# A change to a kernel

A Trainium2 kernel in raw Bass. Each change is traced through the code before it is run; then its result is given, and at the end why.

## The inputs

From the reference program:

~~~python
kernel_name = 'mk_flamingo_gated_d2_seqx_r4_d90d05'
~~~

The reference program's inputs, by name, type and shape:

~~~text
x: float32 [16, 256, 256]
ctx_1024: float32 [16, 256, 256]
g_xattn: float32 [2]
g_ffn: float32 [2]
L0_xattn_Wq_w: float32 [256, 256]
L0_xattn_Wq_b: float32 [256]
L0_xattn_Wk_w: float32 [256, 256]
L0_xattn_Wk_b: float32 [256]
L0_xattn_Wv_w: float32 [256, 256]
L0_xattn_Wv_b: float32 [256]
L0_xattn_Wo_w: float32 [256, 256]
L0_xattn_Wo_b: float32 [256]
L0_xattn_pos_emb: float32 [16, 64]
L0_ffn_gate_w: float32 [8, 256]
L0_ffn_gate_b: float32 [8]
L0_ffn_w1: float32 [8, 512, 256]
L0_ffn_b1: float32 [8, 512]
L0_ffn_w3: float32 [8, 512, 256]
L0_ffn_b3: float32 [8, 512]
L0_ffn_w2: float32 [8, 256, 256]
L0_ffn_b2: float32 [8, 256]
L0_ffn_sw1: float32 [512, 256]
L0_ffn_sb1: float32 [512]
L0_ffn_sw3: float32 [512, 256]
L0_ffn_sb3: float32 [512]
L0_ffn_sw2: float32 [256, 256]
L0_ffn_sb2: float32 [256]
L1_xattn_w_q: float32 [256, 256]
L1_xattn_b_q: float32 [256]
L1_xattn_w_kv: float32 [256, 512]
L1_xattn_b_kv: float32 [512]
L1_xattn_w_out: float32 [256, 256]
L1_xattn_b_out: float32 [256]
L1_ffn_Wq: float32 [256, 256]
L1_ffn_bq: float32 [256]
L1_ffn_Wk: float32 [256, 256]
L1_ffn_bk: float32 [256]
L1_ffn_Wv: float32 [256, 256]
L1_ffn_bv: float32 [256]
L1_ffn_Wp: float32 [256, 256]
L1_ffn_bp: float32 [256]
L1_ffn_Wr: float32 [15, 256]
L1_ffn_br: float32 [15]
L1_ffn_Ws: float32 [2, 256]
L1_ffn_bs: float32 [2]
L1_ffn_temperature: float32 [16, 1, 1]
L1_ffn_query_embedding: float32 [16, 1, 16]
~~~

## The kernel

This version passes the check below. Parts that the changes do not touch are left out, as marked.

~~~python
from contextlib import ExitStack
from itertools import chain
import concourse.bass as bass
from concourse import mybir
F32 = mybir.dt.float32
BF16 = mybir.dt.bfloat16
F16 = mybir.dt.float16
I16 = mybir.dt.int16
U32 = mybir.dt.uint32
ALU = mybir.AluOpType
ACT = mybir.ActivationFunctionType
AX = mybir.AxisListType
P = 128
D = 256
S = 256
B = 16
H = 16
HD = D // H
HB = 2 * HD
HG = P // HD
NC = D // P
NT = S // P
E = 8
NE = E + 1
F = 256
NPOS = 64
EPS = 1e-5
ALPHA = 1.702
LIMIT = 7.0
FLOOR = 2.0 ** -16 - 0.5
SCALE = 64.0
RESET = -1e9
INV_SQRT_HD = HD ** -0.5
MOVES = (32, 16, 8, 4, 2, 1)
TOP = 3
NG = H + 1
RING = 6
STACKS = tuple(a + b for a in ("k_", "q_") for b in ("first", "second", "stack_psum", "stack"))
ATT = ("qT_psum", "k_psum", "v_psum", "v_ready", "q_psum") + STACKS + (
             "scores", "max_ready", "maxT_psum", "maxT_ready", "scoresT", "pT_ready", "pv_done",
       "oH_ready", "heads_psum", "o_ready", "oT_psum", "oT_ready", "y_done")
LN = ("loads", "var_ready", "rstd_ready", "xn_ready", "xT_psum", "xT_ready")
GROUP_LOADS = ("first_loads", "second_loads", "third_loads")
SEMS = (["loads", *GROUP_LOADS, "stores", "transposed", "first", "evacuated", "consts", "step", "pool_step", "dve_core", "dve_side"]
        + ["core_" + n for n in LN + STACKS + (
            "ctxT_psum", "ctxT_ready", "k_psum", "v_psum", "v_ready", "q_psum", "q_ready",
            "offset_psum", "offset_ready", "scores", "scores_copied", "gates", "c", "shift", "shift_copied", "masks",
            "rises", "rest", "table", "moved", "slope", "steps", "partial", "z_ready", "exp", "pT_psum",
            "pT_ready", "pv_done", "o_ready")]
        + ["tail_" + n for n in ("ctxT_psum", "ctxT_ready", "heads_psum", "o_ready", "oT_psum", "oT_ready", "y_done")]
        + ["ffn_" + n for n in LN[1:] + (
            "x_first", "x_second", "logits", "max_ready", "exp", "cw_ready", "cwT_psum", "cwT_ready", "init", "h1_done",
            "h3_done", "h1_ready", "u_ready", "g_ready", "tanh", "a_ready", "y_done", "acc")]
        + ["cross_" + n for n in LN[1:] + ATT]
        + ["gated_" + n for n in LN[1:] + ATT + ("norm_ready", "rnorm_ready", "q_done", "logits", "glog", "gexp",
                                                 "x_ready")])
PHASES = [0.5] * (H + 1) + [1.4] * (H + 1)
PIECE_TIMES = [4] * (4 + 2 * NE) + [2] * 2 + [6] * 4 + PHASES + [5] * 3 + [3.5] * 7 + PHASES + [4] * 4
PER_BATCH = {
    "loads": 64, "stores": 32, "core_loads": 64, "core_var_ready": 1, "core_rstd_ready": 1, "core_xn_ready": 2,
    "core_xT_psum": 1, "core_xT_ready": 1, "core_k_first": 2, "core_k_second": 2, "core_k_stack_psum": 4,
    "core_k_stack": 4, "core_q_first": 2, "core_q_second": 2, "core_q_stack_psum": 4, "core_q_stack": 4,
    "core_ctxT_psum": 1, "core_ctxT_ready": 1, "core_k_psum": 1, "core_v_psum": 1, "core_v_ready": 1,
    "core_q_psum": 1, "core_q_ready": 2, "core_offset_psum": 1, "core_offset_ready": 1, "tail_ctxT_psum": 1,
    "tail_ctxT_ready": 1, "tail_heads_psum": 2, "tail_o_ready": 2, "tail_oT_psum": 1, "tail_oT_ready": 1,
    "tail_y_done": 1, "ffn_var_ready": 1, "ffn_rstd_ready": 1, "ffn_xn_ready": 2, "ffn_xT_psum": 1,
    "ffn_xT_ready": 1, "ffn_x_first": 2, "ffn_x_second": 2, "ffn_logits": 1, "ffn_max_ready": 1, "ffn_exp": 2,
    "ffn_cw_ready": 1, "ffn_cwT_psum": 1, "ffn_cwT_ready": 1, "ffn_init": 2, "ffn_h1_done": 18, "ffn_h3_done": 18,
    "ffn_h1_ready": 36, "ffn_u_ready": 36, "ffn_g_ready": 9, "ffn_tanh": 9, "ffn_a_ready": 9, "ffn_y_done": 9,
    "ffn_acc": 18, "cross_var_ready": 1, "cross_rstd_ready": 1, "cross_xn_ready": 2, "cross_xT_psum": 1,
    "cross_xT_ready": 1, "cross_k_psum": 1, "cross_v_psum": 1, "cross_v_ready": 1, "cross_q_psum": 1,
    "cross_k_first": 2, "cross_k_second": 2, "cross_k_stack_psum": 4, "cross_k_stack": 4, "cross_q_first": 2,
    "cross_q_second": 2, "cross_q_stack_psum": 4, "cross_q_stack": 4, "cross_scores": 16, "cross_max_ready": 9,
    "cross_maxT_psum": 1, "cross_maxT_ready": 1, "cross_scoresT": 16, "cross_pT_ready": 16, "cross_pv_done": 4,
    "cross_oH_ready": 4, "cross_heads_psum": 2, "cross_o_ready": 2, "cross_oT_psum": 1, "cross_oT_ready": 1,
    "cross_y_done": 1, "gated_var_ready": 1, "gated_rstd_ready": 1, "gated_xn_ready": 2, "gated_xT_psum": 1,
    "gated_xT_ready": 1, "gated_qT_psum": 1, "gated_k_psum": 1, "gated_v_psum": 1, "gated_v_ready": 1,
    "gated_q_psum": 1, "gated_k_first": 2, "gated_k_second": 2, "gated_k_stack_psum": 4, "gated_k_stack": 4,
    "gated_q_first": 2, "gated_q_second": 2, "gated_q_stack_psum": 4, "gated_q_stack": 4, "gated_scores": 16,
    "gated_max_ready": 9, "gated_maxT_psum": 1, "gated_maxT_ready": 1, "gated_scoresT": 16, "gated_pT_ready": 16,
    "gated_pv_done": 4, "gated_oH_ready": 4, "gated_heads_psum": 2, "gated_o_ready": 2, "gated_oT_psum": 1,
    "gated_oT_ready": 1, "gated_y_done": 1, "gated_norm_ready": 1, "gated_rnorm_ready": 1, "gated_q_done": 1,
    "gated_logits": 1, "gated_glog": 1, "gated_gexp": 1, "gated_x_ready": 1,
}
LAG = 3
PIECES = [0] * H
for at in range(len(PIECE_TIMES)):
    PIECES[int((sum(PIECE_TIMES[:at]) + PIECE_TIMES[at] / 2) * H / sum(PIECE_TIMES))] += 1
FIRST = [(2 * n + 1) // 3 for n in PIECES]
AHEAD = [1, 1, 0, 1, 1, 2] + [1] * (H - 6)
G = B * H
SLOTS = G + H + LAG
def side_pieces(s):
    return (PIECES[(s - LAG) % H], FIRST[(s - LAG) % H]) if s >= H + LAG else (0, 0)
def ahead_pieces(s):
    return AHEAD[s % H] if s >= 5 and s < G + 5 else 0
def raised_by(b):
    return {name: b * n for name, n in PER_BATCH.items()}
class Kernel:
    pass
class Norm:
    pass
class Attention:
    def __init__(self, wq, wk, wv, wo, bq, bk, bv, tbo):
        self.wq, self.wk, self.wv, self.wo = wq, wk, wv, wo
        self.bq, self.bk, self.bv, self.tbo = bq, bk, bv, tbo
def zero(nc, k):
    nc.gpsimd.sem_clear(range(k.sem[SEMS[0]].num, k.sem[SEMS[-1]].num + 1))
    nc.all_engine_barrier()
def stepper(eng, sem):
    count = [0]
    def step(ins, wait=True):
        count[0] += 1
        ins.then_inc(sem, 1)
        if wait:
            eng.wait_ge(sem, count[0])
        return count[0]
    return step
def transpose_weights(nc, k, groups, small_loads=()):
    sem = k.sem
    blocks, after = [], {}
    for g, group in enumerate(groups):
        after[len(blocks)] = g
        for _, destinations, view in group:
            blocks += [(dst, view) for dst in destinations]
    with nc.Block() as block:
        @block.sync
        def _(sp):
            n = 0
            for g, group in enumerate(groups):
                for src, destinations, _ in group:
                    rows = len(destinations)
                    sp.dma_start(k.stage[:, n:n + rows, :], src.rearrange("(r p) n -> p r n", p=P))\
                        .then_inc(sem[GROUP_LOADS[g]], 16)
                    n += rows
            for dst, src in small_loads:
                sp.dma_start(dst, src).then_inc(sem["loads"], 16)
            if small_loads:
                sp.wait_ge(sem["loads"], 16 * len(small_loads))
        @block.tensor
        def _(pe):
            for n in range(len(blocks)):
                if n in after:
                    pe.wait_ge(sem[GROUP_LOADS[after[n]]], 16 * len(groups[after[n]]))
                if n >= 8:
                    pe.wait_ge(sem["evacuated"], n - 7)
                for c in range(NC):
                    last = nc.tensor.transpose(k.bank[n % 8][:, c * P:(c + 1) * P],
                                               k.stage[:, n, c * P:(c + 1) * P], k.ident[:])
                last.then_inc(sem["transposed"], 1)
        def source(n):
            src = k.bank[n % 8][:, 0:D].rearrange("p (c r) -> p c r", c=NC)
            return src.rearrange("p c (j t) -> p c t j", t=2) if blocks[n][1] == "parity" else src
        @block.scalar
        def _(act):
            for n, (dst, view) in enumerate(blocks):
                if view == "parity":
                    act.wait_ge(sem["transposed"], n + 1)
                    nc.scalar.activation(dst[0], source(n), ACT.Copy, scale=SCALE).then_inc(sem["first"], 1)
        @block.vector
        def _(dve):
            firsts = 0
            for n, (dst, view) in enumerate(blocks):
                src = source(n)
                if view == "parity":
                    firsts += 1
                    dve.wait_ge(sem["first"], firsts)
                    for par in range(2):
                        last = nc.vector.scalar_tensor_tensor(dst[1][:, :, par, :], src[:, :, par, :], SCALE,
# ... lines 170 to 173 left out
                if view == "half":
                    nc.vector.tensor_scalar(dst, src, 0.5, None, ALU.mult).then_inc(sem["evacuated"], 1)
                else:
                    nc.vector.tensor_copy(dst, src).then_inc(sem["evacuated"], 1)
    zero(nc, k)
def norm_vector(nc, k, dve, step, n, p, at):
    sem = k.sem
    for t in range(NT):
        step(nc.vector.bn_stats(n.stats[:, t, :], n.x[:, t, :]))
        step(nc.vector.bn_aggr(n.mean_var[:, t, :], n.stats[:, t, :]))
    nc.vector.tensor_scalar(n.var[:], n.mean_var[:, :, 1], EPS, None, ALU.add).then_inc(sem[p + "var_ready"], 1)
    dve.wait_ge(sem[p + "rstd_ready"], at[p + "rstd_ready"] + 1)
    for t in range(NT):
        nc.vector.tensor_scalar(n.xn[:, t, :], n.x[:, t, :], n.mean_var[:, t, 0:1], n.rstd[:, t:t + 1],
                                ALU.subtract, ALU.mult).then_inc(sem[p + "xn_ready"], 1)
def norm_pool(nc, k, pool, n, p, at):
    pool.wait_ge(k.sem[p + "var_ready"], at[p + "var_ready"] + 1)
    nc.gpsimd.tensor_tensor(n.rstd[:], n.var[:], k.neghalf[:, 0:NT], ALU.pow)\
        .then_inc(k.sem[p + "rstd_ready"], 1)
def transpose_tokens(nc, k, bank, src):
    for c in range(NC):
        for t in range(NT):
            last = nc.tensor.transpose(bank[:, c * S + t * P:c * S + (t + 1) * P],
                                       src[:, t, c * P:(c + 1) * P], k.ident[:])
    return last
def whole(tile):
    return tile[:, :, :].rearrange("p a b -> p (a b)")
def feature_projection(nc, w, src, bank):
    for g in range(NC):
        for c in range(NC):
            last = nc.tensor.matmul(bank[:, g * S:(g + 1) * S], w[:, c, g * P:(g + 1) * P], src[:, c, :],
                                    start=(c == 0), stop=(c == NC - 1))
    return last
def token_projection(nc, w, src, bank):
    for t in range(NT):
        for c in range(NC):
            last = nc.tensor.matmul(bank[:, t * D:(t + 1) * D], src[:, c, t * P:(t + 1) * P], w[:, c, :],
                                    start=(c == 0), stop=(c == NC - 1))
    return last
def first_part(nc, bank, bias, parts, signal):
    for g in range(NC):
        src = bank[:, g * S:(g + 1) * S]
        if bias is None:
            ins = nc.scalar.activation(parts[:, 0, g, :], src, ACT.Copy)
        else:
            ins = nc.scalar.activation(parts[:, 0, g, :], src, ACT.Identity, bias=bias[:, g:g + 1])
        ins.then_inc(signal, 1)
def second_part(nc, bank, bias, parts, signal):
    for g in range(NC):
        src = bank[:, g * S:(g + 1) * S]
        nc.vector.scalar_tensor_tensor(parts[:, 1, g, :], src, 0.0 if bias is None else bias[:, g:g + 1],
                                       parts[:, 0, g, :], ALU.add, ALU.subtract).then_inc(signal, 1)
def stack_pair(nc, k, order, parts, m, bank):
    r = slice(HB * m, HB * (m + 1))
    for c in range(NC):
        for n in range(2):
            last = nc.tensor.matmul(bank[:, c * S:(c + 1) * S], k.select[r, order, n, :], parts[r, n, c, :],
                                    start=(n == 0), stop=(n == 1))
    return last
def copy_stacks(nc, act, m, bank, stack, done, signal, before):
    act.wait_ge(done, before + m + 1)
    nc.scalar.activation(stack[:, m::P // HB, :], bank[:].rearrange("p (c s) -> p c s", c=NC), ACT.Copy)\
        .then_inc(signal, 1)
def stack_of(h):
    pair = h % HG // 2
    return h // HG * (P // HB) + pair, slice(64 * (h % 2), 64 * (h % 2 + 1))
def scores(nc, h, queries, keys, bank):
    n, r = stack_of(h)
    for t in range(NT):
        last = nc.tensor.matmul(bank[:, t * S:(t + 1) * S], queries[r, n, t * P:(t + 1) * P], keys[r, n, :],
                                start=True, stop=True)
    return last
def out_rows(h):
    return slice(32 * (h % 4), 32 * (h % 4 + 1)), h // 4
def weigh_four(nc, v, width, pT, g, bank, group):
    for c in range(NT):
        for h in range(4 * g, 4 * g + 4):
            rows, _ = out_rows(h)
            last = nc.tensor.matmul(bank[rows, group * S:(group + 1) * S], v[:, c, h * width:h * width + 32],
                                    pT[h % len(pT)][:, c, :], start=(c == 0), stop=(c == NT - 1),
                                    tile_position=(0, 32 * (h % 4)))
    return last
def heads_to_tokens(nc, k, t, bank, src):
    for g in range(H // 4):
        last = nc.tensor.transpose(bank[:, g * P:(g + 1) * P], src[:, g, t * P:(t + 1) * P], k.ident[:])
    return last
def ahead_tensor(nc, k, pe, b):
    at = raised_by(b)
# ... lines 262 to 281 left out
    for t in range(NT):
        for g in range(NC):
            last = nc.tensor.matmul(bank[:, t * H + g * HG:t * H + (g + 1) * HG],
                                    k.core_qT[:, g, t * P:(t + 1) * P], k.first[:], start=True, stop=True)
    last.then_inc(sem["core_offset_psum"], 1)
    yield
# ... lines 288 to 300 left out
def core_tensor(nc, k, pe, side, ahead):
    sem = k.sem
    def raw(g):
        b, h = divmod(g, H)
        if g >= 1:
            pe.wait_ge(sem["core_scores_copied"], (NT + 1) * g)
        if h < HG and h % 2 == 0:
            pe.wait_ge(sem["core_k_stack"], P // HB * b + h // 2 + 1)
            pe.wait_ge(sem["core_q_stack"], P // HB * b + h // 2 + 1)
        scores(nc, h, k.core_queries, k.core_keys, k.bank[0]).then_inc(sem["core_scores"], 1)
    def table(g):
        if g >= 1:
            pe.wait_ge(sem["core_slope"], g)
        n, r = stack_of(g % H)
        for t in range(NT):
            last = nc.tensor.matmul(k.bank[1][:, t * S:(t + 1) * S], k.core_queries[r, n, t * P:(t + 1) * P],
                                    k.table[r, :], start=True, stop=True)
        last.then_inc(sem["core_table"], 1)
    def values(n):
        pe.wait_ge(sem["core_pT_ready"], 4 * n + 4)
        if n % (H // 4) == 0:
            pe.wait_ge(sem["core_v_ready"], n // (H // 4) + 1)
        weigh_four(nc, k.core_v, HD, k.core_pT, n % (H // 4), k.bank[3], 0).then_inc(sem["core_pv_done"], 1)
    raw(0)
    table(0)
    raw(1)
    for s in range(SLOTS):
        pieces, first = side_pieces(s)
        if 6 <= s < G + 3 and s % 4 == 2:
            values((s - 6) // 4)
        for _ in range(first):
            next(side)
        g = s - 2
        if 0 <= g < G:
            pe.wait_ge(sem["core_exp"], NT * (g + 1))
            if g >= 1:
                pe.wait_ge(sem["core_pT_ready"], g)
            if g >= 4 and g % 4 == 0:
                pe.wait_ge(sem["core_o_ready"], g // 4)
            transpose_tokens(nc, k, k.bank[3], k.core_prob).then_inc(sem["core_pT_psum"], 1)
        if s + 2 < G:
            raw(s + 2)
        for _ in range(pieces - first):
            next(side)
        if s + 1 < G:
            table(s + 1)
        for _ in range(ahead_pieces(s)):
            next(ahead, None)
def ahead_scalar(nc, k, act, b):
    at = raised_by(b)
    sem = k.sem
    bank = k.bank[2]
    act.wait_ge(sem["core_ctxT_psum"], at["core_ctxT_psum"] + 1)
    nc.scalar.activation(whole(k.core_ctxT), bank[:], ACT.Copy).then_inc(sem["core_ctxT_ready"], 1)
    yield
    yield
    act.wait_ge(sem["core_xT_psum"], at["core_xT_psum"] + 1)
    nc.scalar.activation(whole(k.core_norm.xT), bank[:], ACT.Copy).then_inc(sem["core_xT_ready"], 1)
    yield
    act.wait_ge(sem["core_k_psum"], at["core_k_psum"] + 1)
    first_part(nc, bank, k.bk_cope, k.core_k_parts, sem["core_k_first"])
    yield
    act.wait_ge(sem["core_q_psum"], at["core_q_psum"] + 1)
    for g in range(NC):
        nc.scalar.activation(k.core_qT[:, g, :], bank[:, g * S:(g + 1) * S], ACT.Identity,
                             bias=k.bq_cope[:, g:g + 1]).then_inc(sem["core_q_ready"], 1)
    first_part(nc, bank, k.bq_cope, k.core_q_parts, sem["core_q_first"])
    yield
    act.wait_ge(sem["core_offset_psum"], at["core_offset_psum"] + 1)
    nc.scalar.activation(k.core_offset[:, b % 2, :], bank[:, 0:NT * H], ACT.Copy)\
        .then_inc(sem["core_offset_ready"], 1)
    yield
    for m in range(P // HB):
        if b >= 1:
            act.wait_ge(sem["core_table"], H * (b - 1) + HG + 2 * m + 2)
        copy_stacks(nc, act, m, bank, k.core_keys, sem["core_k_stack_psum"], sem["core_k_stack"],
                    at["core_k_stack_psum"])
        yield
        copy_stacks(nc, act, m, bank, k.core_queries, sem["core_q_stack_psum"], sem["core_q_stack"],
                    at["core_q_stack_psum"])
        yield
    yield
    yield
def core_scalar(nc, k, act, side, ahead):
    sem = k.sem
    def gates(g):
        act.wait_ge(sem["core_scores"], g + 1)
        if g >= 1:
            act.wait_ge(sem["core_c"], g)
            act.wait_ge(sem["core_gates"], g)
        gate = k.gate[:, :, 0:S]
        nc.scalar.activation(gate, k.bank[0][:].rearrange("p (t s) -> p t s", t=NT), ACT.Tanh,
                             scale=-0.5 * INV_SQRT_HD).then_inc(sem["core_scores_copied"], 1)
        act.wait_ge(sem["core_scores_copied"], (NT + 1) * g + 1)
        nc.scalar.activation(gate, gate, ACT.Identity, scale=0.5, bias=k.half[:]).then_inc(sem["core_gates"], 1)
    def keep_scores(g):
        b, h = divmod(g, H)
        if g >= 3:
            act.wait_ge(sem["core_partial"], g - 2)
        for t in range(NT):
            nc.scalar.activation(k.core_scores[:, g % 3, t, :], k.bank[0][:, t * S:(t + 1) * S], ACT.Identity,
                                 bias=k.core_offset[:, b % 2, t * H + h:t * H + h + 1])\
                .then_inc(sem["core_scores_copied"], 1)
    def whole_part(g):
        act.wait_ge(sem["core_c"], g + 1)
        if g >= 1:
            act.wait_ge(sem["core_masks"], g)
            act.wait_ge(sem["core_rises"], g)
        nc.scalar.activation(k.shift[:, :, 0:S], k.c[:, :, 0:S], ACT.Identity, bias=k.floor[:])\
            .then_inc(sem["core_shift"], 1)
    gates(0)
    keep_scores(0)
    whole_part(0)
    for s in range(SLOTS):
        pieces, first = side_pieces(s)
        if s < G:
            act.wait_ge(sem["core_shift"], s + 1)
            if s >= 1:
                act.wait_ge(sem["core_rest"], s)
            nc.scalar.activation(k.shift16[:], k.shift[:, :, 0:S], ACT.Copy).then_inc(sem["core_shift_copied"], 1)
        if s + 1 < G:
            gates(s + 1)
            keep_scores(s + 1)
        g = s - 2
        if 0 <= g < G:
            b, h = divmod(g, H)
            act.wait_ge(sem["core_z_ready"], NT * (g + 1))
            if g >= 1:
                act.wait_ge(sem["core_pT_psum"], g)
            for t in range(NT):
                nc.scalar.activation(k.core_prob[:, t, :], k.steps[:, g % 2, t, :], ACT.Exp,
                                     bias=k.negmax[:, g % 2, t:t + 1], scale=-1.0,
                                     accum_out=k.core_sums[:, b % 2, t, h:h + 1]).then_inc(sem["core_exp"], 1)
        if 6 <= s < G + 3 and s % 4 == 2:
            n = (s - 6) // 4
            act.wait_ge(sem["core_pv_done"], n + 1)
            if n >= H // 4:
                act.wait_ge(sem["tail_heads_psum"], NT * (n // (H // 4)))
            nc.scalar.activation(k.core_oH[:, n % (H // 4), :], k.bank[3][:, 0:S], ACT.Copy)\
                .then_inc(sem["core_o_ready"], 1)
        for _ in range(first):
            next(side)
        if 0 <= g < G:
            act.wait_ge(sem["core_pT_psum"], g + 1)
            if g >= 4:
                act.wait_ge(sem["core_pv_done"], g // 4)
            nc.scalar.activation(whole(k.core_pT[g % 4]), k.bank[3][:], ACT.Copy)\
                .then_inc(sem["core_pT_ready"], 1)
        for _ in range(pieces - first):
            next(side)
        if s < G:
            act.wait_ge(sem["core_moved"], s + 1)
            if s >= 1:
                act.wait_ge(sem["core_steps"], 2 * s)
            nc.scalar.activation(whole(k.slope), k.bank[1][:], ACT.Copy).then_inc(sem["core_slope"], 1)
        if s + 1 < G:
            whole_part(s + 1)
        for _ in range(ahead_pieces(s)):
            next(ahead, None)
def ahead_pool(nc, k, pool, b):
    yield
    norm_pool(nc, k, pool, k.core_norm, "core_", raised_by(b))
    for _ in range(15):
        yield
def core_pool(nc, k, pool, side, ahead):
    sem = k.sem
    for s in range(SLOTS):
        g = s - 1
        if 0 <= g < G:
            if s < G:
# ... lines 471 to 482 left out
            pool.wait_ge(sem["core_shift_copied"], s + 1)
            if s >= 1:
                pool.wait_ge(sem["core_steps"], 2 * s)
            nc.gpsimd.tensor_tensor(k.neg_rest[:], k.shift16[:], k.c[:, :, 0:S], ALU.subtract)\
                .then_inc(sem["core_rest"], 1)
        if 0 <= g < G:
            pool.wait_ge(sem["core_steps"], 2 * g + 2)
            nc.gpsimd.tensor_tensor(k.partial[:], k.partial[:], k.core_scores[:, g % 3], ALU.add)\
                .then_inc(sem["core_partial"], 1)
            pool.wait_ge(sem["core_partial"], g + 1)
        if s < G:
            pool.wait_ge(sem["core_rest"], s + 1)
        for _ in range(side_pieces(s)[0]):
            next(side)
        for _ in range(ahead_pieces(s)):
            next(ahead, None)
def ahead_vector(nc, k, dve, step, b):
    at = raised_by(b)
    sem = k.sem
    yield
    dve.wait_ge(sem["core_loads"], at["core_loads"] + 16 * 2 * NT)
    norm_vector(nc, k, dve, step, k.core_norm, "core_", at)
    yield
    yield
    dve.wait_ge(sem["core_k_first"], at["core_k_first"] + NC)
# ... lines 508 to 512 left out
    for _ in range(10):
# ... lines 514 to 518 left out
def core_vector(nc, k, dve, step, side, ahead):
    sem = k.sem
    flat = "p t s -> p (t s)"
    def scan(g):
        dve.wait_ge(sem["core_gates"], g + 1)
        if g >= 1:
            dve.wait_ge(sem["core_rest"], g)
            dve.wait_ge(sem["core_shift_copied"], g)
            dve.wait_ge(sem["core_rises"], g)
        nc.vector.tensor_tensor_scan(
            k.c[:].rearrange(flat)[:, ::-1], k.gate[:].rearrange(flat)[:, ::-1],
            k.cap[:].rearrange(flat)[:, ::-1], 0.0, ALU.add, ALU.max).then_inc(sem["core_c"], 1)
    def rises(g):
        dve.wait_ge(sem["core_shift"], g + 1)
        if g >= 2:
            dve.wait_ge(sem["core_steps"], 2 * (g - 2) + 1)
        nc.vector.tensor_tensor(k.rises[:, g % 2], k.shift[:, :, 1:S + 1], k.shift[:, :, 0:S], ALU.is_equal)\
            .then_inc(sem["core_rises"], 1)
    def head_sums(b):
        dve.wait_ge(sem["core_exp"], NT * H * (b + 1))
        step(nc.vector.reciprocal(k.core_rsum[:], k.core_sums[:, b % 2]))
    tab = k.bank[1][:].rearrange("p (t s) -> p t s", t=NT)
    scan(0)
    for s in range(SLOTS):
        pieces, _ = side_pieces(s)
        if s >= H + LAG and s % H == LAG:
            head_sums(s // H - 1)
        if s < G:
            dve.wait_ge(sem["core_shift"], s + 1)
            for n, b in enumerate(MOVES):
                last = nc.vector.tensor_scalar(k.masks[:, n], k.shift[:, :, 0:S], b, None, ALU.bitwise_and)
            last.then_inc(sem["core_masks"], 1)
            rises(s)
            for n, b in enumerate(MOVES):
                if n == 0:
                    dve.wait_ge(sem["core_table"], s + 1)
                    dve.wait_ge(sem["core_masks"], s + 1)
                else:
                    dve.wait_ge(sem["dve_core"], moved)
                move = nc.vector.copy_predicated(tab[:, :, 0:S - b], k.masks[:, n, :, 0:S - b], tab[:, :, b:S])
                if b > 1:
                    moved = step(move, wait=False)
                else:
                    move.then_inc(sem["core_moved"], 1)
        if s + 1 < G:
            scan(s + 1)
        for _ in range(pieces):
            next(side)
        g = s - 1
        if 0 <= g < G:
            dve.wait_ge(sem["core_steps"], 2 * g + 1)
            z = k.steps[:, g % 2]
            summed = step(nc.vector.tensor_tensor_scan(z.rearrange(flat)[:, ::-1], k.keep[:].rearrange(flat)[:, ::-1],
                                                       z.rearrange(flat)[:, ::-1], 0.0, ALU.mult, ALU.add),
                          wait=False)
            dve.wait_ge(sem["core_partial"], g + 1)
            dve.wait_ge(sem["dve_core"], summed)
            for t in range(NT):
                nc.vector.tensor_tensor_reduce(
                    out=z[:, t, :], in0=z[:, t, :], in1=k.partial[:, t, :], scale=-INV_SQRT_HD,
                    scalar=3e38, op0=ALU.add, op1=ALU.min, accum_out=k.negmax[:, g % 2, t:t + 1])\
                    .then_inc(sem["core_z_ready"], 1)
            dve.wait_ge(sem["core_z_ready"], NT * (g + 1))
        for _ in range(ahead_pieces(s)):
            next(ahead, None)
def side_tensor(nc, k, pe, b):
    at = raised_by(b)
    sem = k.sem
    n = k.norm
    pe.wait_ge(sem["core_o_ready"], (b + 1) * H // 4)
    if b >= 1:
        pe.wait_ge(sem["gated_glog"], b)
    for t in range(NT):
        heads_to_tokens(nc, k, t, k.bank[4 + t], k.core_oH).then_inc(sem["tail_heads_psum"], 1)
    yield
    pe.wait_ge(sem["tail_o_ready"], at["tail_o_ready"] + NT)
# ... lines 595 to 613 left out
    def up(m):
        e, par = divmod(m, 2)
        if m == 0:
            pe.wait_ge(sem["ffn_x_second"], at["ffn_x_second"] + NC)
        for w, bank, signal in ((k.w1, 4, "ffn_h1_done"), (k.w3, 5 + m % 2, "ffn_h3_done")):
            if bank == 4 and m >= 1:
                pe.wait_ge(sem["ffn_h1_ready"], at["ffn_h1_ready"] + 2 * m)
            if bank != 4 and m >= 2:
                pe.wait_ge(sem["ffn_u_ready"], at["ffn_u_ready"] + 2 * (m - 1))
            for f in range(2):
                for n, (c, a, b) in enumerate(products):
                    last = nc.tensor.matmul(k.bank[bank][:, f * S:(f + 1) * S],
                                            w[:, e, a, c, par, f * P:(f + 1) * P], k.x_parts[:, b, c, :],
                                            start=(n == 0), stop=(n == len(products) - 1))
            last.then_inc(sem[signal], 1)
    def down(e):
        pe.wait_ge(sem["ffn_a_ready"], at["ffn_a_ready"] + e + 1)
        if e == 0:
            pe.wait_ge(sem["ffn_init"], at["ffn_init"] + 2)
        else:
            pe.wait_ge(sem["ffn_acc"], at["ffn_acc"] + 2 * e)
        for t in range(NT):
            for f in range(2):
                last = nc.tensor.matmul(k.bank[7][:, t * D:(t + 1) * D], k.a[:, e % 2, f, t * P:(t + 1) * P],
                                        k.w2[:, e, f, :], start=(f == 0), stop=(f == 1))
        last.then_inc(sem["ffn_y_done"], 1)
# ... lines 640 to 644 left out
    for t in range(NT):
        last = nc.tensor.transpose(k.bank[7][0:NE, t * P:(t + 1) * P], k.cw[:, t, :], k.ident[:])
    last.then_inc(sem["ffn_cwT_psum"], 1)
    yield
    up(2)
    pe.wait_ge(sem["ffn_cwT_ready"], at["ffn_cwT_ready"] + 1)
    for t in range(NT):
        last = nc.tensor.matmul(k.bank[7][:, t * D:(t + 1) * D], k.cwT[0:NE, t * P:(t + 1) * P],
                                k.b2[0:NE, :], start=True, stop=True)
    last.then_inc(sem["ffn_init"], 1)
    yield
    up(3)
    down(0)
    yield
    for e in range(2, NE):
        up(2 * e)
        yield
        up(2 * e + 1)
        down(e - 1)
        yield
    down(NE - 1)
    yield
    yield
    yield from attention_tensor(nc, k, pe, "cross", at)
    yield from attention_tensor(nc, k, pe, "gated", at)
def side_scalar(nc, k, act, b):
    at = raised_by(b)
# ... lines 672 to 684 left out
    def first_linear(m):
        e, par = divmod(m, 2)
        act.wait_ge(sem["ffn_h1_done"], at["ffn_h1_done"] + m + 1)
        if m >= 2:
            act.wait_ge(sem["ffn_u_ready"], at["ffn_u_ready"] + 2 * (m - 1))
        for f in range(2):
            nc.scalar.activation(k.h1[:, m % 2, f, :], k.bank[4][:, f * S:(f + 1) * S], ACT.Identity,
                                 bias=k.b1[:, par, f, e:e + 1], scale=SCALE ** -2)\
                .then_inc(sem["ffn_h1_ready"], 1)
# ... lines 694 to 699 left out
    yield
    for e in range(NE):
        if e >= 1:
            first_linear(2 * e)
            if e == 1:
                act.wait_ge(sem["ffn_cwT_psum"], at["ffn_cwT_psum"] + 1)
                nc.scalar.activation(k.cwT[0:NE, :], k.bank[7][0:NE, 0:S], ACT.Copy)\
                    .then_inc(sem["ffn_cwT_ready"], 1)
            yield
# ... lines 709 to 716 left out
def side_pool(nc, k, pool, b):
    at = raised_by(b)
    yield
    yield
    norm_pool(nc, k, pool, k.norm, "ffn_", at)
    for _ in range(2 + 2 * NE + 2):
        yield
    for kind in ("cross", "gated"):
# ... lines 725 to 727 left out
        if kind == "gated":
            yield
            pool.wait_ge(k.sem[p + "norm_ready"], at[p + "norm_ready"] + 1)
            nc.gpsimd.tensor_tensor(k.rnorm[:], k.sumsq[:], k.neghalf[:], ALU.pow)\
                .then_inc(k.sem[p + "rnorm_ready"], 1)
        for _ in range((5 if kind == "gated" else 3) + 2 * H + (6 if kind == "gated" else 5)):
            yield
def side_vector(nc, k, dve, step, b):
    at = raised_by(b)
# ... lines 737 to 757 left out
    def hidden(m):
        e, par = divmod(m, 2)
        dve.wait_ge(sem["ffn_h3_done"], at["ffn_h3_done"] + m + 1)
        for f in range(2):
            dve.wait_ge(sem["ffn_h1_ready"], at["ffn_h1_ready"] + 2 * m + f + 1)
            nc.vector.scalar_tensor_tensor(k.u[:, par, f, :], k.bank[5 + m % 2][:, f * S:(f + 1) * S],
                                           k.b3[:, par, f, e:e + 1], k.h1[:, m % 2, f, :],
                                           ALU.add, ALU.mult).then_inc(sem["ffn_u_ready"], 1)
        dve.wait_ge(sem["ffn_u_ready"], at["ffn_u_ready"] + 2 * m + 2)
    both = "p f s -> p (f s)"
    def gate_part(e):
        hidden(2 * e)
        if e >= 1:
            dve.wait_ge(sem["ffn_a_ready"], at["ffn_a_ready"] + e)
        nc.vector.tensor_scalar(k.eg, k.u[:, 0].rearrange(both), LIMIT, None, ALU.min)\
            .then_inc(sem["ffn_g_ready"], 1)
    def linear_part(e):
        hidden(2 * e + 1)
        step(nc.vector.tensor_scalar(k.el, k.u[:, 1].rearrange(both), -LIMIT, LIMIT, ALU.max, ALU.min), wait=False)
        dve.wait_ge(sem["ffn_tanh"], at["ffn_tanh"] + e + 1)
        step(nc.vector.scalar_tensor_tensor(k.eg, k.eth, 1.0, k.eg, ALU.add, ALU.mult))
        if e >= 2:
            dve.wait_ge(sem["ffn_y_done"], at["ffn_y_done"] + e - 1)
        nc.vector.scalar_tensor_tensor(k.a[:, e % 2].rearrange(both), k.el, 1.0, k.eg,
                                       ALU.add, ALU.mult).then_inc(sem["ffn_a_ready"], 1)
    def accumulate(e):
        dve.wait_ge(sem["ffn_y_done"], at["ffn_y_done"] + e + 1)
        for t in range(NT):
            nc.vector.scalar_tensor_tensor(k.acc[:, t, :], k.bank[7][:, t * D:(t + 1) * D],
                                           k.cw[:, t, e:e + 1], k.acc[:, t, :], ALU.mult, ALU.add)\
                .then_inc(sem["ffn_acc"], 1)
        dve.wait_ge(sem["ffn_acc"], at["ffn_acc"] + 2 * e + 2)
# ... lines 790 to 817 left out
    yield
    for e in range(2, NE):
        gate_part(e)
        yield
# ... lines 822 to 824 left out
    yield
    accumulate(NE - 1)
    step(nc.vector.scalar_tensor_tensor(whole(k.norm.x), whole(k.acc), k.tanh_g[:, 2:3], whole(k.norm.x),
                                        ALU.mult, ALU.add))
# ... lines 829 to 831 left out
def add_to_x(nc, k, step, bank, scale, bias_row):
    x = k.norm.x
    step(nc.vector.scalar_tensor_tensor(whole(x), bank[:], scale, whole(x), ALU.mult, ALU.add))
    step(nc.vector.tensor_tensor(x[:], x[:], bias_row[:].unsqueeze(1).broadcast_to([P, NT, D]), ALU.add))
def attention_tensor(nc, k, pe, kind, at):
# ... lines 837 to 840 left out
    def keys_and_values(src):
        feature_projection(nc, w.wk, src, k.bank[5]).then_inc(sem[p + "k_psum"], 1)
        token_projection(nc, w.wv, src, k.bank[6]).then_inc(sem[p + "v_psum"], 1)
    def key_stacks():
        pe.wait_ge(sem[p + "k_second"], at[p + "k_second"] + NC)
        pe.wait_ge(sem[p + "v_ready"], at[p + "v_ready"] + 1)
        for m in range(P // HB):
            if m >= 2:
                pe.wait_ge(sem[p + "k_stack"], at[p + "k_stack"] + m - 1)
            stack_pair(nc, k, 1, k.k_parts, m, k.bank[5 + m % 2]).then_inc(sem[p + "k_stack_psum"], 1)
# ... lines 851 to 856 left out
    if kind == "gated":
        token_projection(nc, w.wq, n.xT, k.bank[7]).then_inc(sem[p + "q_psum"], 1)
        keys_and_values(n.xT)
    else:
        feature_projection(nc, w.wq, n.xT, k.bank[7]).then_inc(sem[p + "q_psum"], 1)
    yield
    if kind == "gated":
# ... lines 864 to 868 left out
        transpose_tokens(nc, k, k.bank[4], k.qn).then_inc(sem[p + "qT_psum"], 1)
    else:
        key_stacks()
    yield
# ... lines 873 to 892 left out
    def weigh_values(g):
        pe.wait_ge(sem[p + "pT_ready"], at[p + "pT_ready"] + 4 * g + 4)
        if g >= 2:
            pe.wait_ge(sem[p + "oH_ready"], at[p + "oH_ready"] + g - 1)
        weigh_four(nc, k.v, HD + 1, k.pT, g, k.bank[4], g % 2).then_inc(sem[p + "pv_done"], 1)
    pe.wait_ge(sem[p + "maxT_ready"], at[p + "maxT_ready"] + 1)
    for h in range(H):
# ... lines 900 to 907 left out
        last.then_inc(sem[p + "scoresT"], 1)
        if h >= 4 and h % 4 == 0:
            weigh_values(h // 4 - 1)
        yield
# ... lines 912 to 931 left out
def attention_scalar(nc, k, act, kind, at):
# ... lines 933 to 935 left out
    def keys():
        act.wait_ge(sem[p + "k_psum"], at[p + "k_psum"] + 1)
        first_part(nc, k.bank[5], w.bk, k.k_parts, sem[p + "k_first"])
    def key_stacks():
        for m in range(P // HB):
            copy_stacks(nc, act, m, k.bank[5 + m % 2], k.keys, sem[p + "k_stack_psum"], sem[p + "k_stack"],
                        at[p + "k_stack_psum"])
# ... lines 943 to 947 left out
    if kind == "gated":
        keys()
    else:
        act.wait_ge(sem[p + "q_psum"], at[p + "q_psum"] + 1)
        first_part(nc, k.bank[7], w.bq, k.q_parts, sem[p + "q_first"])
# ... lines 953 to 973 left out
    def values(g):
        act.wait_ge(sem[p + "pv_done"], at[p + "pv_done"] + g + 1)
        nc.scalar.activation(k.oH[:, g, :], k.bank[4][:, g % 2 * S:(g % 2 + 1) * S], ACT.Copy)\
            .then_inc(sem[p + "oH_ready"], 1)
# ... lines 978 to 1120 left out
            def core_loads(b):
                if b >= 1:
                    sp.wait_ge(sem["core_offset_psum"], b)
                    sp.wait_ge(sem["core_q_stack_psum"], P // HB * b)
                for t in range(NT):
                    sp.dma_start(k.core_ctx[:, t, :], k.ctx_rows(b, t)).then_inc(sem["core_loads"], 16)
                    sp.dma_start(k.core_norm.x[:, t, :], k.x_rows(b, t)).then_inc(sem["core_loads"], 16)
            def store(b):
                sp.wait_ge(sem["gated_x_ready"], b + 1)
                for t in range(NT):
                    sp.dma_start(k.out_rows(b, t), k.norm.x[:, t, :]).then_inc(sem["stores"], 16)
                sp.wait_ge(sem["stores"], 16 * NT * (b + 1))
# ... lines 1133 to 1147 left out
        def _(pool):
            side = chain.from_iterable(side_pool(nc, k, pool, b) for b in range(B))
            ahead = chain.from_iterable(ahead_pool(nc, k, pool, b) for b in range(B))
            for _ in range(sum(AHEAD)):
                next(ahead)
            core_pool(nc, k, pool, side, ahead)
        @block.tensor
        def _(pe):
            side = chain.from_iterable(side_tensor(nc, k, pe, b) for b in range(B))
            ahead = chain.from_iterable(ahead_tensor(nc, k, pe, b) for b in range(B))
            for _ in range(sum(AHEAD)):
                next(ahead)
            core_tensor(nc, k, pe, side, ahead)
        @block.scalar
        def _(act):
            side = chain.from_iterable(side_scalar(nc, k, act, b) for b in range(B))
            ahead = chain.from_iterable(ahead_scalar(nc, k, act, b) for b in range(B))
            for _ in range(sum(AHEAD)):
                next(ahead)
            core_scalar(nc, k, act, side, ahead)
        @block.vector
        def _(dve):
            side_step = stepper(dve, sem["dve_side"])
            core_step = stepper(dve, sem["dve_core"])
            side = chain.from_iterable(side_vector(nc, k, dve, side_step, b) for b in range(B))
            ahead = chain.from_iterable(ahead_vector(nc, k, dve, core_step, b) for b in range(B))
            for _ in range(sum(AHEAD)):
                next(ahead)
            core_vector(nc, k, dve, core_step, side, ahead)
    zero(nc, k)
def build(nc, x, ctx_in, g_xattn, g_ffn, Wq0, bq0, Wk0, bk0, Wv0, bv0, Wo0, bo0, pos_emb,
# ... lines 1179 to 1181 left out
    with ExitStack() as ctx:
        k = Kernel()
        k.stack = ctx
        def sb(name, shape, dt=F32):
            return k.stack.enter_context(nc.sbuf_tensor(name, shape, dt))
        k.sem = {name: ctx.enter_context(nc.semaphore(name)) for name in SEMS}
        k.banks = ctx.enter_context(nc.psum_tensor("banks", [P, 8, 512], F32))
# ... lines 1189 to 1210 left out
        k.first = sb("first", [P, HG])
# ... lines 1212 to 1313 left out
        def expert_group(a1, a3, a2, at):
            half = P // 2
            group = []
            for dst, src in ((k.w1, a1), (k.w3, a3)):
                group.append((src, [[dst[:, at, part, :, :, r * half:(r + 1) * half]
                                     .rearrange("p e c t j -> p (e c) t j") for part in range(2)]
                                    for r in range(2 * F // P)], "parity"))
            group.append((a2, [k.w2[:, at, :, r * P:(r + 1) * P].rearrange("p e f n -> p (e f) n")
                               for r in range(D // P)], "half"))
            return group
# ... lines 1324 to 1362 left out
            def _(act):
                step = stepper(act, sem["dve_side"])
                step(nc.scalar.activation(k.tanh_g[:], k.g_raw[:], ACT.Tanh))
                act.wait_ge(sem["consts"], 1)
                step(nc.scalar.activation(k.temp_tmp[:, 1, :], k.temp_tmp[:, 0, :], ACT.Exp, scale=-1.0))
                step(nc.scalar.activation(k.temp_tmp[:, 2, :], k.temp_tmp[:, 1, :], ACT.Ln, bias=1.0))
            @block.tensor
            def _(pe):
                for n, w in enumerate((k.wo_cope, k.wo_cross)):
                    for c in range(NC):
                        last = nc.tensor.matmul(k.bank[n][:, 0:D], k.bv_raw[:, n, c:c + 1].broadcast_to([P, P]),
                                                w[:, c, :], start=(c == 0), stop=(c == NC - 1))
                last.then_inc(sem["transposed"], 1)
# ... lines 1376 to 1402 left out
            def _(pe):
                for n in range(2):
                    for par in range(2):
                        for f in range(2):
                            at = (2 * n + par) * 2 + f
                            src = k.bias_rows[:, n, :].rearrange("e (f j t) -> e t f j", f=2, t=2)[:, par, f, :]
                            nc.tensor.transpose(k.bank[0][:, at * 16:at * 16 + NE], src, k.ident[0:NE, 0:NE])
                for c in range(NC):
                    last = nc.tensor.transpose(k.bank[2][:, c * 32:(c + 1) * 32],
                                               k.small_rows[:, c * P:(c + 1) * P], k.ident[0:32, 0:32])
                last.then_inc(sem["transposed"], 1)
            @block.vector
            def _(dve):
                dve.wait_ge(sem["transposed"], 1)
                src = k.bank[0][:, 0:128].rearrange("p (m e) -> p m e", e=16)
                for n, (dst, scale) in enumerate(((k.b1, 1.0 / SCALE), (k.b3, SCALE))):
                    nc.vector.tensor_scalar(dst[:].rearrange("p t f e -> p (t f) e"),
                                            src[:, 4 * n:4 * n + 4, 0:NE], scale, None, ALU.mult)
                src = k.bank[2][:, 0:64].rearrange("p (c n) -> p c n", c=NC)
                nc.vector.tensor_copy(k.wgate[:], src[:, :, 0:E])
                nc.vector.tensor_copy(k.wrs[:], src[:, :, E:E + NG])
# ... lines 1424 to 1448 left out
        def norm(name, x, xn, xT):
            n = Norm()
            n.x, n.xn, n.xT = x, xn, xT
            n.stats = sb(name + "stats", [P, NT, 6])
            n.mean_var = sb(name + "mean_var", [P, NT, 2])
            n.var = sb(name + "var", [P, NT])
            n.rstd = sb(name + "rstd", [P, NT])
            return n
# ... lines 1457 to 1505 left out
            def _(dve):
                nc.vector.memset(k.gate[:, :, S:S + 1], RESET)
                nc.vector.memset(k.shift[:, :, S:S + 1], 0)
                nc.vector.memset(v_heads[:, :, :, HD:HD + 1], 1.0)
                nc.vector.memset(k.v[:, :, H * (HD + 1):], 0.0)
                nc.vector.memset(k.core_v[:, :, D:], 0.0)
                nc.vector.memset(k.cw[:, :, E:NE], 1.0)
        zero(nc, k)
        all_batches(nc, k)
_INS = ['x', 'ctx_1024', 'g_xattn', 'g_ffn', 'L0_xattn_Wq_w', 'L0_xattn_Wq_b', 'L0_xattn_Wk_w', 'L0_xattn_Wk_b',
# ... lines 1516 to 1521 left out
def kernel(**inputs):
# ... lines 1523 to 1528 left out
    for name in _INS:
        a = _np.ascontiguousarray(inputs[name])
        arrays[f"in_{name}"] = a
        args.append(nc.dram_tensor(f"in_{name}", a.shape, _mybir.dt.from_np(a.dtype), kind="ExternalInput").ap())
    out = nc.dram_tensor("out_0", (B, S, D), F32, kind="ExternalOutput").ap()
# ... lines 1534 to 1536 left out
~~~

## The check

Each version is built for the chip and then run in the instruction-level simulator with its race detector on. The run must end, and the outputs must be finite and agree with the reference within bounds. A version can fail by a data race, a semaphore race, a deadlock, NaN or inf, wrong values, a read of memory that it has not written, or a refusal by the build. The simulator fills memory that was never written with NaN and refuses most reads of bytes that still belong to an earlier tile.

## Change 1, to the kernel above

~~~diff
--- before.py
+++ after.py
@@ -54,8 +54,6 @@
         + ["cross_" + n for n in LN[1:] + ATT]
         + ["gated_" + n for n in LN[1:] + ATT + ("norm_ready", "rnorm_ready", "q_done", "logits", "glog", "gexp",
                                                  "x_ready")])
-PHASES = [0.5] * (H + 1) + [1.4] * (H + 1)
-PIECE_TIMES = [4] * (4 + 2 * NE) + [2] * 2 + [6] * 4 + PHASES + [5] * 3 + [3.5] * 7 + PHASES + [4] * 4
 PER_BATCH = {
     "loads": 64, "stores": 32, "core_loads": 64, "core_var_ready": 1, "core_rstd_ready": 1, "core_xn_ready": 2,
     "core_xT_psum": 1, "core_xT_ready": 1, "core_k_first": 2, "core_k_second": 2, "core_k_stack_psum": 4,
@@ -82,18 +80,24 @@
     "gated_oT_ready": 1, "gated_y_done": 1, "gated_norm_ready": 1, "gated_rnorm_ready": 1, "gated_q_done": 1,
     "gated_logits": 1, "gated_glog": 1, "gated_gexp": 1, "gated_x_ready": 1,
 }
-LAG = 3
-PIECES = [0] * H
-for at in range(len(PIECE_TIMES)):
-    PIECES[int((sum(PIECE_TIMES[:at]) + PIECE_TIMES[at] / 2) * H / sum(PIECE_TIMES))] += 1
-FIRST = [(2 * n + 1) // 3 for n in PIECES]
-AHEAD = [1, 1, 0, 1, 1, 2] + [1] * (H - 6)
+LAG = 4
+MAXIMA = ("0" + 4 * "2" + 4 * "3" + 4 * "4" + 4 * "6" + "6", 5 * "F" + 12 * "M" + "L")
+PLAN = [("136", "FMM"), ("245", "FFM"), ("135", "FFM"), ("135", "FFM"), ("135", "FFM"), ("1245", "FFFM"),
+        ("1245", "FFML"), ("1346", "FFML"), MAXIMA, (12 * "5", 5 * "F" + 7 * "L"), ("00000346", "FFFFFMMM"),
+        ("346", "FMM"), ("046", "FMM"), MAXIMA, (14 * "5", 6 * "F" + 8 * "L"), ("000346", "FFFMML"), ("1", "F")]
+AHEAD = [1, 1, 1, 1, 1, 1, 0, 0, 2, 1, 1, 1, 2, 1, 1, 1]
 G = B * H
-SLOTS = G + H + LAG
+SLOTS = G + H + LAG + 1
+def side_plan(s):
+    b, q = divmod(s - H - LAG, H)
+    rest = PLAN[H] if q == 0 and 1 <= b <= B else ("", "")
+    new = PLAN[q] if 0 <= b < B else ("", "")
+    return rest[0] + new[0], rest[1] + new[1]
 def side_pieces(s):
-    return (PIECES[(s - LAG) % H], FIRST[(s - LAG) % H]) if s >= H + LAG else (0, 0)
+    groups = side_plan(s)[1]
+    return groups.count("F"), groups.count("M"), groups.count("L")
 def ahead_pieces(s):
-    return AHEAD[s % H] if s >= 5 and s < G + 5 else 0
+    return AHEAD[s % H] if s >= 8 else 0
 def raised_by(b):
     return {name: b * n for name, n in PER_BATCH.items()}
 class Kernel:
@@ -325,7 +329,7 @@
     table(0)
     raw(1)
     for s in range(SLOTS):
-        pieces, first = side_pieces(s)
+        first, middle, final = side_pieces(s)
         if 6 <= s < G + 3 and s % 4 == 2:
             values((s - 6) // 4)
         for _ in range(first):
@@ -340,10 +344,12 @@
             transpose_tokens(nc, k, k.bank[3], k.core_prob).then_inc(sem["core_pT_psum"], 1)
         if s + 2 < G:
             raw(s + 2)
-        for _ in range(pieces - first):
+        for _ in range(middle):
             next(side)
         if s + 1 < G:
             table(s + 1)
+        for _ in range(final):
+            next(side)
         for _ in range(ahead_pieces(s)):
             next(ahead, None)
 def ahead_scalar(nc, k, act, b):
@@ -412,7 +418,7 @@
     keep_scores(0)
     whole_part(0)
     for s in range(SLOTS):
-        pieces, first = side_pieces(s)
+        first, middle, final = side_pieces(s)
         if s < G:
             act.wait_ge(sem["core_shift"], s + 1)
             if s >= 1:
@@ -446,7 +452,7 @@
                 act.wait_ge(sem["core_pv_done"], g // 4)
             nc.scalar.activation(whole(k.core_pT[g % 4]), k.bank[3][:], ACT.Copy)\
                 .then_inc(sem["core_pT_ready"], 1)
-        for _ in range(pieces - first):
+        for _ in range(middle):
             next(side)
         if s < G:
             act.wait_ge(sem["core_moved"], s + 1)
@@ -455,6 +461,8 @@
             nc.scalar.activation(whole(k.slope), k.bank[1][:], ACT.Copy).then_inc(sem["core_slope"], 1)
         if s + 1 < G:
             whole_part(s + 1)
+        for _ in range(final):
+            next(side)
         for _ in range(ahead_pieces(s)):
             next(ahead, None)
 def ahead_pool(nc, k, pool, b):
@@ -492,7 +500,7 @@
             pool.wait_ge(sem["core_partial"], g + 1)
         if s < G:
             pool.wait_ge(sem["core_rest"], s + 1)
-        for _ in range(side_pieces(s)[0]):
+        for _ in range(sum(side_pieces(s))):
             next(side)
         for _ in range(ahead_pieces(s)):
             next(ahead, None)
@@ -534,13 +542,16 @@
             dve.wait_ge(sem["core_steps"], 2 * (g - 2) + 1)
         nc.vector.tensor_tensor(k.rises[:, g % 2], k.shift[:, :, 1:S + 1], k.shift[:, :, 0:S], ALU.is_equal)\
             .then_inc(sem["core_rises"], 1)
+    def some_pieces(places, n):
+        for _ in range(places.count(str(n))):
+            next(side)
     def head_sums(b):
         dve.wait_ge(sem["core_exp"], NT * H * (b + 1))
         step(nc.vector.reciprocal(k.core_rsum[:], k.core_sums[:, b % 2]))
     tab = k.bank[1][:].rearrange("p (t s) -> p t s", t=NT)
     scan(0)
     for s in range(SLOTS):
-        pieces, _ = side_pieces(s)
+        places = side_plan(s)[0]
         if s >= H + LAG and s % H == LAG:
             head_sums(s // H - 1)
         if s < G:
@@ -558,12 +569,15 @@
                 move = nc.vector.copy_predicated(tab[:, :, 0:S - b], k.masks[:, n, :, 0:S - b], tab[:, :, b:S])
                 if b > 1:
                     moved = step(move, wait=False)
+                    some_pieces(places, n)
                 else:
                     move.then_inc(sem["core_moved"], 1)
+        else:
+            for n in range(len(MOVES) - 1):
+                some_pieces(places, n)
         if s + 1 < G:
             scan(s + 1)
-        for _ in range(pieces):
-            next(side)
+        some_pieces(places, len(MOVES) - 1)
         g = s - 1
         if 0 <= g < G:
             dve.wait_ge(sem["core_steps"], 2 * g + 1)
@@ -579,6 +593,7 @@
                     scalar=3e38, op0=ALU.add, op1=ALU.min, accum_out=k.negmax[:, g % 2, t:t + 1])\
                     .then_inc(sem["core_z_ready"], 1)
             dve.wait_ge(sem["core_z_ready"], NT * (g + 1))
+        some_pieces(places, len(MOVES))
         for _ in range(ahead_pieces(s)):
             next(ahead, None)
 def side_tensor(nc, k, pe, b):
~~~

### Trace

1. Hunks in order.
 - `PHASES` and `PIECE_TIMES` are removed.
 - `LAG` goes 3 to 4. `PIECES`/`FIRST` give way to `MAXIMA`/`PLAN`, `AHEAD` is reordered, `SLOTS` becomes `G + H + LAG + 1`, `side_plan` is new, `side_pieces` returns three counts, and `ahead_pieces` starts at s = 8 with no upper bound.
 - `core_tensor`: side pieces run in three groups, the last after `table(s + 1)` (bank 1).
 - `core_scalar`: three groups, the last after `whole_part(s + 1)` (`k.shift`).
 - `core_pool`: the sum of the three counts.
 - `core_vector`: side pieces run at places 0 to 4 between the moves, 5 after the scan, 6 after the z part.
 - No buffer, bank or semaphore is added.

2. Constants: D = 256, H = 16, HD = 16, HB = 32, HG = 8, NT = 2, B = 16, so G = 256. The old `SLOTS` is 256 + 16 + 3 = 275, last s = 274. The new one is 256 + 16 + 4 + 1 = 277, last s = 276.

3. Does the plan hold as many pieces as the generators yield? The old list has 22 + 2 + 4 + 34 + 3 + 7 + 34 + 4 = 110 entries. `PLAN` by entry: 3, 3, 3, 3, 3, 4, 4, 4, 18, 12, 8, 3, 3, 18, 14, 6, 1. The sum is 110. `MAXIMA` has 1 + 4 + 4 + 4 + 4 + 1 = 18 places and 5 + 12 + 1 = 18 letters; the other entries also have equal lengths. The four engines therefore advance `side` equally.

4. First and last trips of `side_plan`. At s = 4, `divmod(-16, 16)` gives b = -1, q = 0; both tests fail and nothing runs. At s = 20, b = 0 and q = 0: `rest` is empty and `new` is ("136", "FMM"). At s = 36, b = 1: `rest` ("1", "F") precedes `new`, so places "1136" and letters "FFMM". At s = 276, b = 16 and q = 0: `1 <= b <= B` admits the rest ("1", "F"), while `0 <= b < B` rejects new work. The extra slot exists for this single last piece.

5. Is the ahead work still early enough? The new `AHEAD` sums to 6 + 0 + 10 = 16, as before. From s = 8 the pieces are 2, 1, 1, 1, 2, 1, so eight are done after slot 13. On ScalarE pieces 7 and 8 are the m = 0 key and query stacks. `raw(16)` is issued at s = 14 and needs `core_k_stack` and `core_q_stack` at 5. Pieces 9 and 10 are done by slot 15, before `raw(18)` at 16; 11 and 12 by slot 17, before `raw(20)` at 18; 13 and 14 by slot 19, before `raw(22)` at 20. The tensor side of these pieces is partly left out; the printed order fits exactly.

6. Can stacks be overwritten too soon? For b = 1, m = 0 ScalarE waits `core_table` >= 0 + 8 + 0 + 2 = 10, met by `table(9)`, issued in slot 8; the copy is in slot 12. For m = 3 it waits for 16, `table(15)` in slot 14, and copies in slots 18 and 19. The Trainium skill's TensorE page says matmuls start and complete in program order, so the `raw` reads issued earlier are finished too. That wait closes the hazard.

7. Does the unbounded `ahead_pieces` overrun? The calls in the core loops are `next(ahead, None)`, so an exhausted chain costs nothing.

8. Could a VectorE piece between moves wait on work behind those moves? ScalarE's L group stands after the slope copy, which waits `core_moved` s + 1, and after `whole_part(s + 1)`, which waits `core_c` s + 2, that is `scan(s + 1)`. TensorE's L group stands after `table(s + 1)`, which waits `core_slope` s + 1. Every L therefore needs VectorE place 5 or 6. Entry 6: fourth place "5". Entry 7: "6". `MAXIMA`: last "6". Entries 9 and 14: all "5". Entry 15: last "6". The F and M groups need only slot s - 1 results of VectorE's core work: `gates(s + 1)` waits `core_c` s + 1, the exponent of s - 2 waits `core_z_ready` 2(s - 1). Assuming equal-index pieces pair, which the left-out side bodies would have to confirm, no cycle appears here.

9. Are all place digits run? While s < G, the moves n = 0 to 4 have b > 1 and call `some_pieces`; 5 and 6 follow. For s >= G the `else` covers 0 to 4. At s = 276 place "1" is thus reachable in code, provided VectorE gets past the lines before it.

10. What stands before it? The unchanged lines `if s >= H + LAG and s % H == LAG:` and `head_sums(s // H - 1)`. With `LAG` = 4 they fire at s = 20, 36, and so on.
 - s = 20: `head_sums(0)` waits `core_exp` >= 32. Head 15 is exponentiated in ScalarE slot 17, so the wait is met.
 - s = 148: `head_sums(8)` waits 2 * 16 * 9 = 288, met after g = 143, slot 145.
 - s = 260: `head_sums(15)` waits 512, met after g = 255, slot 257.
 - s = 276: 276 = 17 * 16 + 4, so the remainder is 4 and the condition holds. `head_sums(16)` waits `core_exp` >= 2 * 16 * 17 = 544.

11. Can `core_exp` reach 544? Its printed increment is the `ACT.Exp` in `core_scalar`, NT = 2 per g under `0 <= g < G`, so 2 * 256 = 512 in all. The side pieces use `ffn_exp` and other names. `zero` clears only after the block. The old schedule ended at s = 274, remainder 2 against LAG 3, so its last call was at s = 259 with b = 15. The extra slot creates a seventeenth call.

12. Consequence: VectorE stops at the start of slot 276, ahead of its last side piece of batch 15. The wait cannot be satisfied on any schedule, whatever the left-out lines of `side_vector` hold.

13. Weighing: piece counts, ahead deadlines and place/letter pairing hold on the printed lines. The wait for 544 against a final 512 is certain and depends on no timing; no earlier fault was found. The forecast is that the run hangs near its end, with VectorE waiting for ever on `core_exp`.

Verdict before the run: it deadlocks (chance of passing: 3 in 100).

### Result

The version deadlocked.

~~~text
DeadlockException: Deadlock detected!
simulate(): machine quiescent with 6 timeline(s) still parked — deadlock:
  The program has branches, so an instruction said to be still to come may never run.
  Core 0: DVE is stuck at I-55091 (Reciprocal, kernel.py:550): core_exp (Sem151) is 512 and must be >= 544. Everything found on this core that adds to it has run; ACT I-38428 (Activation, kernel.py:437) is the last in program order.
  Core 0: ACT is stuck at I-55132 (EventSemaphore, just after kernel.py:1010): barrier_Pool_Activation_PE_DVE_SP_release (Sem97) is 0 and must be >= 1. PL I-55141 (EventSemaphore, just before kernel.py:112) would add 4, but comes 1 instruction after I-55140, where PL is stuck; 1 more instruction would add to it.
  Core 0: PE is stuck at I-55134 (EventSemaphore, just after kernel.py:214): barrier_Pool_Activation_PE_DVE_SP_release (Sem97) is 0 and must be >= 1. PL I-55141 (EventSemaphore, just before kernel.py:112) would add 4, but comes 1 instruction after I-55140, where PL is stuck; 1 more instruction would add to it.
  Core 0: PL is stuck at I-55140 (EventSemaphore, just before kernel.py:112): barrier_Pool_Activation_PE_DVE_SP_gather (Sem96) is 2 and must be >= 4. SP I-55137 (Drain, just after kernel.py:1146) would add 1, but comes 3 instructions after I-1359, where SP is stuck; 5 more instructions would add to it.
  Core 0: SP is stuck at I-1359 (DMACopy, kernel.py:1146): gated_x_ready (Sem254) is 15 and must be >= 16. DVE I-55125 (TensorTensor, kernel.py:1128) would add 1, but comes 18 instructions after I-55091, where DVE is stuck.
~~~

## Trying a fix

Steps 10 to 12 found it: DVE, at the Reciprocal of line 550, needs `core_exp` 544 while it ends at 512, so `gated_x_ready` stays 15 for SP. The repair must drop the call `head_sums(16)` and keep slot 276's side piece; bounding the condition does both.

~~~diff
--- before.py
+++ after.py
@@ -553,5 +553,5 @@
     for s in range(SLOTS):
         places = side_plan(s)[0]
-        if s >= H + LAG and s % H == LAG:
+        if H + LAG <= s < G + H + LAG and s % H == LAG:
             head_sums(s // H - 1)
         if s < G:
~~~

The bound is 256 + 16 + 4 = 276, so `head_sums` runs at s = 20 to 260, once for each of the 16 batches, and slot 276 goes straight to place "1" for the last side piece. That piece can then raise `gated_x_ready` to 16 and release SP. No count on another semaphore changes. A race or wrong values that the deadlock hid remain possible, since the reordered side bodies are partly left out, but the other engines already finished. Chance of passing: 90 in 100.

The patched version passed the check.

The run confirms the cure on the simulator; it was not run on a chip. The bound removes a wait that nothing could satisfy, adds no order and gives up neither an overlap nor a part of the change; no second place to mend shows in the printed lines. The forecast's "the other engines already finished" is false of SP, which was stuck at I-1359 before its last store. Its "No count on another semaphore changes" overlooks `dve_core`: the dropped call's `step` would have added 1 to it and waited for that count. That call never ran, and no printed line waits on `dve_core` after it.

## Why change 1 failed

A wait above the total that its semaphore can ever reach never ends; the code's own arithmetic gives this rule. The Trainium skill's page on debugging hangs lists unsatisfiable semaphore waits as a cause, so a chip would hang too (not run). Before the change the loop itself protected the lines: it ended before the remainder could match `LAG` for a batch that does not exist, so the condition needed no upper bound.

The trace in hindsight. Steps 10 and 11 decided it, and they hold; the run also bore out step 12.

One word in step 1 is inexact: `AHEAD` is not merely reordered, since it goes from one 0 and one 2 to two of each, with the sum still 16; nothing later rests on it.

Steps 5 and 8 rested partly on left-out bodies (`ahead_tensor`, the side generators). The patched version, which changes only the `head_sums` guard, ran to its end and passed, so in the simulator those bodies brought no deadlock.

To carry over. When a change alters a loop's slot count or lag, evaluate every modulo-triggered call at the new last slots, and compare the semaphore total it waits for with the total the increments can ever reach.
